# A change to a kernel

A Trainium2 kernel in raw Bass. Each change is traced through the code before it is run; then its result is given, and at the end why.

## The inputs

From the reference program:

~~~python
kernel_name = 'mk_xattn_seq_d4_seqx_r8_2d4f05'
~~~

The reference program's inputs, by name, type and shape:

~~~text
x: float32 [8, 256, 128]
ctx_768: float32 [8, 64, 96]
L0_xattn_wq1: float32 [128, 1024]
L0_xattn_wk1: float32 [128, 1024]
L0_xattn_wv1: float32 [128, 1024]
L0_xattn_wo1: float32 [1024, 128]
L0_xattn_bo1: float32 [128]
L0_xattn_wq2: float32 [128, 1024]
L0_xattn_wk2: float32 [96, 1024]
L0_xattn_wv2: float32 [96, 1024]
L0_xattn_wo2: float32 [1024, 128]
L0_xattn_bo2: float32 [128]
L0_xattn_w_ff1: float32 [128, 1024]
L0_xattn_b_ff1: float32 [1024]
L0_xattn_w_ff2: float32 [512, 128]
L0_xattn_b_ff2: float32 [128]
L0_xattn_g1: float32 [128]
L0_xattn_b1: float32 [128]
L0_xattn_g2: float32 [128]
L0_xattn_b2: float32 [128]
L0_xattn_g3: float32 [128]
L0_xattn_b3: float32 [128]
L1_xattn_Wq: float32 [128, 128]
L1_xattn_Wk: float32 [128, 96]
L1_xattn_Wv: float32 [128, 96]
L1_xattn_Wo: float32 [128, 128]
L1_xattn_bo: float32 [128]
L2_xattn_pre_w1: float32 [96, 128]
L2_xattn_pre_w2: float32 [128, 128]
L2_xattn_norm_w: float32 [4, 128]
L2_xattn_in_proj_w: float32 [4, 512, 128]
L2_xattn_conv_w: float32 [4, 256, 4]
L2_xattn_conv_b: float32 [4, 256]
L2_xattn_x_proj_w: float32 [4, 40, 256]
L2_xattn_dt_proj_w: float32 [4, 256, 8]
L2_xattn_dt_proj_b: float32 [4, 256]
L2_xattn_A_log: float32 [4, 256, 16]
L2_xattn_D_param: float32 [4, 256]
L2_xattn_out_proj_w: float32 [4, 128, 256]
L2_xattn_final_norm_w: float32 [128]
L3_xattn_ln1_g: float32 [128]
L3_xattn_ln1_b: float32 [128]
L3_xattn_ln2_g: float32 [128]
L3_xattn_ln2_b: float32 [128]
L3_xattn_ln3_g: float32 [128]
L3_xattn_ln3_b: float32 [128]
L3_xattn_Wq1: float32 [128, 1024]
L3_xattn_Wk1: float32 [128, 1024]
L3_xattn_Wv1: float32 [128, 1024]
L3_xattn_Wo1: float32 [1024, 128]
L3_xattn_bo1: float32 [128]
L3_xattn_Wq2: float32 [128, 1024]
L3_xattn_Wk2: float32 [96, 1024]
L3_xattn_Wv2: float32 [96, 1024]
L3_xattn_Wo2: float32 [1024, 128]
L3_xattn_bo2: float32 [128]
L3_xattn_Wff1: float32 [128, 1024]
L3_xattn_bff1: float32 [1024]
L3_xattn_Wff2: float32 [512, 128]
L3_xattn_bff2: float32 [128]
~~~

## The kernel

This version passes the check below. Parts that the changes do not touch are left out, as marked.

~~~python
from contextlib import ExitStack
import concourse.bass as bass
from concourse import mybir
F32 = mybir.dt.float32
F32R = mybir.dt.float32r
ALU = mybir.AluOpType
ACT = mybir.ActivationFunctionType
AX = mybir.AxisListType
P = 128
BATCH, TOKENS, DIM = 8, 256, 128
CTX, CTX_DIM = 64, 96
SEQ = CTX + TOKENS
HEADS = 16
PAIRS = HEADS // 2
FF = 512
STATES, DT_RANK, CONV = 16, 8, 4
INNER = 2
# ... lines 18 to 28 stand in the diff
        def sb(name, shape, dt=F32):
            return ctx.enter_context(nc.sbuf_tensor(name, shape, dt))
        def sem(name):
            return ctx.enter_context(nc.semaphore(name))
        resid = sb("resid", [P, BATCH, SEQ])
        mean_w = sb("mean_w", [P, P])
        ident = sb("ident", [P, P])
        sel = sb("sel", [P, 32, P], F32R)
        ctxT = sb("ctxT", [CTX_DIM, BATCH * CTX])
        small = sb("small", [P, 64])
# ... lines 39 to 43 left out
        bq2 = sb("bq2", [P, PAIRS, 2 * P])
        wv2 = sb("wv2", [P, PAIRS, CTX_DIM])
        bo2 = sb("bo2", [P, PAIRS, 2 * P])
        wf1 = sb("wf1", [P, 2 * FF])
# ... lines 48 to 71 stand in the diff
        CROSS = ("foldm_full foldm_a foldm_d kx_full kx_a kx_d ctxb v_full v_free xb s_full max sub exp sum rinv scaled "
                 "pt_full0 pt_full1 pt_free0 pt_free1 y_full resid")
        FFN = "g_full g_free a_full gelu ff y_full resid"
        LN = "mean cent sq var lnv rstd xhat done"
        ph = {}
        def instances(name, signals, who):
            sems = phase(name, signals)
            for k, (n, folds) in enumerate(who):
                ph[n] = dict(first=(k == 0), seqs=BATCH * k, folds=folds, **sems)
        instances("self", SELF, [("self0", 0), ("self3", PAIRS)])
        instances("cross", CROSS, [("cross0", 0), ("cross1", 16), ("cross3", 24)])
        instances("ff", FFN, [("ff0", 0), ("ff3", 0)])
# ... lines 84 to 93 stand in the diff
               "bo1": 18, "final": 19, "bf01": 20, "bf31": 28}
        def vec(name, n=1, at=0):
            c = VEC[name] + at
# ... lines 97 to 102 left out
        def ln_buffers():
# ... lines 104 to 106 left out
            sq = a.take(4 * BANK).rearrange("p (c t) -> p c t", t=BANK)
            return xn, cent, sq
        def ln_tensor(pe, s, before):
            xn, cent, sq = ln_buffers()
# ... lines 111 to 117 left out
        def ln_scalar(act, s, before=None):
            xn, cent, sq = ln_buffers()
# ... lines 120 to 127 left out
        def ln_vector(dve, s, g, b):
            xn, cent, sq = ln_buffers()
# ... lines 130 to 138 left out
        def fold_pieces(groups):
            cols = HEADS // groups * P
            return [(g, c) for g in range(groups) for c in range(0, cols, BANK)], min(cols, BANK)
        def fold_tensor(pe, a, b, groups, parts, full, freed, past, k):
# ... lines 143 to 145 left out
            for g, c in pieces:
                if k >= 4:
                    pe.wait_ge(freed[k % 2], past // 2 + (k - 4) // 2 + 1)
                at = g * (HEADS // groups * P) + c
# ... lines 150 to 152 left out
        def fold_copy(eng, copy, par, dst, groups, parts, full, freed, past, k, scale):
            pieces, n = fold_pieces(groups)
            dst = dst[:].rearrange("p h c -> p (h c)")
            for g, c in pieces:
                at = g * (HEADS // groups * P) + c
# ... lines 158 to 162 left out
        def act_copy(o, i, scale=1.0):
            return nc.scalar.activation(o, i, ACT.Copy, scale=scale)
        def dve_copy(o, i, scale=1.0):
            return nc.vector.tensor_scalar(o, i, scale, None, ALU.mult) if scale != 1.0 else nc.vector.tensor_copy(o, i)
# ... lines 167 to 289 left out
                def turn(st):
                    q, t = divmod(st, 2)
                    act.wait_ge(s["pt_full1"], nb * STEPS + (st + 1))
                    act_copy(pt[:, q % 2, 2:4, :, t * P:(t + 1) * P], ps[:, 5, :].rearrange("p (i j t) -> p i j t", i=2, j=2)).then_inc(s["pt_free1"], 1)
# ... lines 294 to 330 left out
                def turn(st):
                    q, t = divmod(st, 2)
                    dve.wait_ge(s["pt_full0"], nb * STEPS + (st + 1))
                    dve_copy(pt[:, q % 2, 0:2, :, t * P:(t + 1) * P], ps[:, 4, :].rearrange("p (i j t) -> p i j t", i=2, j=2)).then_inc(s["pt_free0"], 1)
# ... lines 335 to 452 left out
                def turn(t):
                    act.wait_ge(s["pt_full1"], nb * 2 + (t + 1))
                    act_copy(pt[:, 4:8, t * P:(t + 1) * P], ps[:, 5, :].rearrange("p (g t) -> p g t", g=4)).then_inc(s["pt_free1"], 1)
# ... lines 456 to 463 left out
        def cross_vector(dve, s, groups, scale, bias):
# ... lines 465 to 472 left out
            with dve.Fori(0, BATCH) as b:
                nb = b + s["seqs"]
                p, pt = B["p"], B["pt"]
                mx, sm, ri = B["max"], B["sum"], B["rinv"]
# ... lines 477 to 487 left out
                def turn(t):
                    dve.wait_ge(s["pt_full0"], nb * 2 + (t + 1))
                    dve_copy(pt[:, 0:4, t * P:(t + 1) * P], ps[:, 4, :].rearrange("p (g t) -> p g t", g=4)).then_inc(s["pt_free0"], 1)
# ... lines 491 to 497 left out
                nc.vector.scalar_tensor_tensor(tokens(b), ps[:, 6, 0:TOKENS], vec(bias), tokens(b), ALU.add, ALU.add).then_inc(s["resid"], 1)
# ... lines 499 to 520 left out
        def ff_tensor(pe, s, lnp, weights):
# ... lines 522 to 524 left out
            with pe.Fori(0, BATCH) as b:
# ... lines 526 to 535 left out
                for m in range(4):
                    pe.wait_ge(s["ff"], nb * 4 + (m + 5))
                    mm = nc.tensor.matmul(ps[:, 6, 0:TOKENS], wf2[:, m, :], prod[:, m, :], start=(m == 0), stop=(m == 3))
# ... lines 539 to 550 left out
        def ff_vector(dve, s, bias, out_bias):
# ... lines 552 to 555 left out
                dve.sem_inc(s["resid"], 1)
            with dve.Fori(0, BATCH) as b:
                nb = b + s["seqs"]
                for m in range(4):
                    dve.wait_ge(s["gelu"], nb * 4 + (m + 5))
                    dve.wait_ge(s["a_full"], nb * 4 + (2 * (m // 2) + 2))
                    nc.vector.scalar_tensor_tensor(prod[:, m, :], ps[:, 4 + m // 2, (m % 2) * TOKENS:(m % 2 + 1) * TOKENS], vec(bias, 1, m), gel[:, m, :],
                                                   ALU.add, ALU.mult).then_inc(s["ff"], 1)
                dve.wait_ge(s["y_full"], nb + 1)
                nc.vector.scalar_tensor_tensor(tokens(b), ps[:, 6, 0:TOKENS], vec(out_bias), tokens(b), ALU.add, ALU.add).then_inc(s["resid"], 1)
# ... lines 566 to 594 stand in the diff
            pe.wait_ge(*PREV)
# ... lines 596 to 792 stand in the diff
                pe.wait_ge(fin["sq"], c + 1)
                nc.tensor.matmul(ps[:, c, :], mean_w[:], sq[:, c, :], start=True, stop=True).then_inc(fin["ms"], 1)
        def final_scalar(act):
            sq = arena[:, 0:4 * BANK].rearrange("p (c t) -> p c t", t=BANK)
            act.wait_ge(*DONE)
            for c in range(4):
                nc.scalar.activation(sq[:, c, :].rearrange("p (a t) -> p a t", a=2), tokens(2 * c, 2), ACT.Square).then_inc(fin["sq"], 1)
# ... lines 800 to 809 left out
        self0, cross0, ff0, cross1 = ph["self0"], ph["cross0"], ph["ff0"], ph["cross1"]
        self3, cross3, ff3 = ph["self3"], ph["cross3"], ph["ff3"]
# ... lines 812 to 816 left out
        def _(sp):
# ... lines 818 to 832 left out
            for dst, n in ((wk2, "wk2_1"), (wv2, "wv2_1")):
                sp.dma_start(dst[:].rearrange("p g c -> p (g c)")[:, 0:CTX_DIM], ins[n]).then_inc(ld["cross1"], 16)
            for dst, n in ((bq2, "bq2_1"), (bo2, "bo2_1")):
                sp.dma_start(dst[:], ins[n]).then_inc(ld["cross1"], 16)
            sp.wait_ge(*resid_done(ff0))
            for dst, n in ((wf1, "wf1_3"), (wf2, "wf2_3")):
                sp.dma_start(dst[:], ins[n]).then_inc(ld["ff3"], 16)
# ... lines 840 to 849 stand in the diff
            sp.wait_ge(ld["out"], BATCH * 16)
        @block.gpsimd
        def _(pool):
            nc.gpsimd.memset(mean_w[:], 1.0 / DIM).then_inc(const["mean"], 1)
            nc.gpsimd.memset(ident[:], 0.0).then_inc(const["pool"], 1)
# ... lines 855 to 861 stand in the diff
                nc.gpsimd.affine_select(out=selt, in_=selt, compare_op=ALU.not_equal, fill=1.0, base=-32 * k,
                                        pattern=[[-1, 32], [0, P]], channel_multiplier=1).then_inc(const["pool"], 1)
            self_pool(pool, self0, ph["ln01"])
# ... lines 865 to 870 left out
        def _(act):
# ... lines 872 to 887 left out
            ff_scalar(act, ff3, ph["ln33"], "bf31")
        @block.vector
        def _(dve):
# ... lines 891 to 897 stand in the diff
            cross_vector(dve, cross0, PAIRS, 0.125, "bo02")
            ln_vector(dve, ph["ln03"], "g03", "b03")
            ff_vector(dve, ff0, "bf01", "bf02")
# ... lines 901 to 919 left out
            cross_tensor(pe, cross1, 1, resid_done(ff0), (ld["cross1"], 64))
# ... lines 921 to 929 left out
def _layouts(i):
# ... lines 931 to 966 left out
                           "L1_xattn_bo", "L2_xattn_final_norm_w"]):
        v[:, k] = f[n]
    v[:, 20:28] = f[a + "b_ff1"].reshape(8, P).T
# ... lines 970 to 995 stand in the diff
    import concourse.bacc as bacc
    from concourse import mybir as mb_
# ... lines 998 to 1007 left out
~~~

## The check

Each version is built for the chip and then run in the instruction-level simulator with its race detector on. The run must end, and the outputs must be finite and agree with the reference within bounds. A version can fail by a data race, a semaphore race, a deadlock, NaN or inf, wrong values, a read of memory that it has not written, or a refusal by the build. The simulator fills memory that was never written with NaN and refuses most reads of bytes that still belong to an earlier tile.

## Change 1, to the kernel above

~~~diff
--- before.py
+++ after.py
@@ -18,11 +18,14 @@
 LAYERS = 4
 EPS = 1e-5
 BANK = 512
+ARENA = 19203
+SEL_AT = 12288
 QUADS = HEADS // 4
 STEPS = 2 * QUADS
-W_IN, W_X, W_DT, W_OUT = 0, 512, 704, 960
-W_CONV, W_CONVB, W_DTB, W_ALOG, W_D, W_NORM = 1216, 1224, 1226, 1228, 1260, 1262
-W_COLS = 1263
+W_DT, W_X_COLS = 192, 448
+V_ALOG, V_CONVB, V_D, V_NORM, V_COLS = 0, 32, 34, 36, 37
+DEEP = 4
+SPLIT = 6
 def program(nc, ins, out):
     ctx = ExitStack()
     with ctx:
@@ -48,24 +51,32 @@
         wf2 = sb("wf2", [P, 4, P])
         pre1 = sb("pre1", [CTX_DIM, P])
         pre2 = sb("pre2", [P, P])
-        mcur = sb("mcur", [P, W_COLS])
-        nega = sb("nega", [P, INNER * STATES])
+        conv_w = sb("conv_w", [P, CONV, 2 * P])
+        w_z = sb("w_z", [P, 2 * P])
+        w_x = sb("w_x", [P, W_X_COLS])
+        w_o = sb("w_o", [P, 2 * P])
+        mvec = sb("mvec", [P, LAYERS * V_COLS])
+        nega = sb("nega", [P, LAYERS * 2 * STATES])
+        nega_cur = sb("nega_cur", [P, 2, 2 * STATES])
+        x2 = sb("x2", [P, 2, SEQ], F32R)
         m1 = sb("m1", [P, HEADS, P])
         m2 = sb("m2", [CTX_DIM, HEADS, P])
         vo2 = sb("vo2", [CTX_DIM, HEADS, P])
-        arena = sb("arena", [P, 20800])
+        raw_w = m1[:].rearrange("p h c -> p (h c)")[:, 0:2 * P]
+        raw_taps = m1[:].rearrange("p h c -> p (h c)")[:, 2 * P:2 * P + CONV * 2 * P].rearrange("p (k c) -> p k c", k=CONV)
+        arena = sb("arena", [P, ARENA])
         class Arena:
             def __init__(self):
                 self.at = 0
             def take(self, cols, parts=P):
                 a = arena[0:parts, self.at:self.at + cols]
                 self.at += cols
-                assert self.at <= 20800, self.at
+                assert self.at <= ARENA, self.at
                 return a
         ps = ctx.enter_context(nc.psum_tensor("ps", [P, 8, BANK], F32))
         def phase(name, signals):
             return {x: sem(f"{name}_{x}") for x in signals.split()}
-        ld = phase("ld", "x self0 cross0 ff0 small pre cross1 self3 cross3 ff3 mamba out")
+        ld = phase("ld", "x self0 cross0 ff0 small pre cross1 self3 cross3 ff3 mvec out")
         const = phase("const", "pool mean ident sel self_zero")
         SELF = ("fold_full fold_free xb kq kq0 kq1 s_full max exp rinv scaled misc_full misc_free "
                 "pt_full0 pt_full1 pt_free0 pt_free1 av ot fold_done")
@@ -84,10 +95,9 @@
         ln = phase("ln", LN)
         for k, n in enumerate(("ln01", "ln02", "ln03", "ln31", "ln32", "ln33")):
             ph[n] = dict(k=4 * k, ready=(ln["done"], 4 * k + 4), **ln)
-        mb = phase("mamba", "pre_full pre_e pre_l pre_s pre_t pre_done w_loaded nega0 nega "
-                            "sq ms lnv rs hn xz xev conv xsil_e xsil_c xsil_l xsil_s xi z_full zsil_e zsil_c zsil_l zsil_s z "
-                            "xd_full x96 hi x2 zdt_full abs relu e l series c s1 s2 dt u "
-                            "bfull cfull da cev dbu h hc yfull y0 yg o_full resid")
+        mb = phase("mamba", "pre_full pre_e pre_l pre_s pre_t pre_done raw w_z w_x w_o fold nega0 nega "
+                            "sq ms lnv rs hn conv cv xe xc xl xs xi z_full z ze zc zl zg zs xd_full x96 hi x2 "
+                            "zdt_full a_cur abs e l c q s1 s2 s3 dt u bfull cfull da cev dbu h hc yfull y0 yg o_full resid")
         fin = phase("fin", "sq ms lnv rs xn")
         VEC = {"g01": 0, "b01": 1, "g02": 2, "b02": 3, "g03": 4, "b03": 5, "bo01": 6, "bo02": 7, "bf02": 8,
                "g31": 9, "b31": 10, "g32": 11, "b32": 12, "g33": 13, "b33": 14, "bo31": 15, "bo32": 16, "bf32": 17,
@@ -566,29 +576,64 @@
         def mamba_buffers():
             a = Arena()
             B = {}
-            def two(name, cols=SEQ):
-                B[name] = a.take(2 * cols).rearrange("p (i t) -> p i t", i=2)
-            for n in ("cv", "e", "xi", "ze", "zs", "c", "r", "a", "dt", "u", "y"):
+            def two(name, sets=1):
+                B[name] = a.take(sets * 2 * SEQ).rearrange("p (s i t) -> p s i t", s=sets, i=2)
+            for n in ("ex", "ez", "cv", "c", "a", "y"):
                 two(n)
-            two("xpad", CONV - 1 + SEQ)
-            for n in ("sq", "rs", "hn"):
+            for n in ("xi", "zs", "dt", "u"):
+                two(n, 2)
+            for n in ("da", "h", "hc"):
+                two(n, DEEP)
+            B["csb"] = a.take(DEEP * SEQ).rearrange("p (s t) -> p s t", s=DEEP)
+            for n in ("sq", "rs", "x96"):
                 B[n] = a.take(SEQ)
-            B["x96"] = a.take(SEQ)
-            B["csb"] = a.take(2 * SEQ).rearrange("p (s t) -> p s t", s=2)
-            for n in ("da", "h", "hc"):
-                B[n] = a.take(2 * 2 * SEQ).rearrange("p (s t) -> p s t", s=2)
-            B["pe"] = a.take(BATCH * CTX)
-            B["pl"] = a.take(BATCH * CTX)
+            B["hn"] = a.take(CONV - 1 + SEQ)
+            B["pe"] = whole(B["h"], 0)[:, 0:BATCH * CTX]
+            B["pl"] = whole(B["h"], 1)[:, 0:BATCH * CTX]
             return B
-        x2 = sb("x2", [P, SEQ], F32R)
+        def whole(t, k=0):
+            return t[:, k, :, :].rearrange("p i t -> p (i t)")
         s = mb
         PREV = (ph["cross1"]["resid"], 2 * BATCH + 1)
-        def each(t, i):
-            return t[:, i, :]
-        def whole(t):
-            return t.rearrange("p i t -> p (i t)")
-        def front_ps():
-            return ps[:, 6:8, 0:SEQ]
+        ps_dbu = ps[:, 0:2, :].rearrange("p k c -> p (k c)")[:, 0:2 * SEQ]
+        ps_b = ps[:, 2, 0:SEQ]
+        ps_c = ps[:, 3, 0:SEQ]
+        ps_y = ps[:, 4:6, 0:SEQ]
+        ps_front = ps[:, 6:8, 0:SEQ]
+        def layer_vector(l, c, n=1):
+            return mvec[:, bass.ds(l * V_COLS + c, n)]
+        def slot_of(b):
+            return resid[:, bass.ds(b, 1), :].rearrange("p a t -> p (a t)")
+        def mamba_loop(eng, front, states, new_layer=None):
+            for n in range(STATES):
+                front(n, 0, 0, 0)
+            states(0, SPLIT, 0, 0, 0, None, (1, 0, 1))
+            def turn(l, b, last):
+                k = b if isinstance(b, int) else 0
+                g = l * BATCH + b
+                def unit(j):
+                    if isinstance(b, int) and k + j >= BATCH:
+                        return None if last else (g + j, l + 1, k + j - BATCH)
+                    return g + j, l, b + j
+                return g, unit(1), unit(2)
+            def run(l, b, par, last):
+                g, one, two = turn(l, b, last)
+                if new_layer is not None and one is not None and isinstance(b, int) and b == BATCH - 2 and not last:
+                    new_layer(l + 1)
+                states(SPLIT, STATES, g, l, par, None, one)
+                if one is not None:
+                    states(0, SPLIT, one[0], one[1], 1 - par, (g, l, b), two)
+                else:
+                    states(0, SPLIT, None, None, 1 - par, (g, l, b), None)
+            def layer(l, last):
+                with eng.Fori(0, BATCH // 2 - 1) as q:
+                    run(l, q * 2, 0, last)
+                    run(l, q * 2 + 1, 1, last)
+                run(l, BATCH - 2, 0, last)
+                run(l, BATCH - 1, 1, last)
+            with eng.Fori(0, LAYERS - 1) as l:
+                layer(l, False)
+            layer(LAYERS - 1, True)
         def mamba_tensor(pe):
             B = mamba_buffers()
             pe.wait_ge(ld["pre"], 32)
@@ -596,197 +641,270 @@
             nc.tensor.matmul(ps[:, 6, :], pre1[:], ctxT[:], start=True, stop=True).then_inc(s["pre_full"], 1)
             pe.wait_ge(s["pre_t"], 1)
             nc.tensor.matmul(ps[:, 7, :], pre2[:], B["pe"], start=True, stop=True).then_inc(s["pre_full"], 1)
-            with pe.Fori(0, LAYERS) as l:
-                with pe.Fori(0, BATCH) as b:
-                    g = l * BATCH + b
-                    pe.wait_ge(s["w_loaded"], l * 16 + 16)
+            def front(n, g, l, p):
+                if n == 0:
                     pe.wait_ge(s["sq"], g + 1)
-                    nc.tensor.matmul(ps[:, 6, 0:SEQ], mean_w[:], B["sq"], start=True, stop=True).then_inc(s["ms"], 1)
-                    pe.wait_ge(s["hn"], g + 1)
-                    for m in range(2):
-                        mm = nc.tensor.matmul(ps[:, 6 + m, 0:SEQ], mcur[:, W_IN + m * P:W_IN + (m + 1) * P], B["hn"], start=True, stop=True)
-                    mm.then_inc(s["xz"], 1)
-                    pe.wait_ge(s["xev"], g + 1)
-                    for m in range(2):
-                        mm = nc.tensor.matmul(ps[:, 6 + m, 0:SEQ], mcur[:, W_IN + (2 + m) * P:W_IN + (3 + m) * P], B["hn"], start=True, stop=True)
-                    mm.then_inc(s["z_full"], 1)
+                    nc.tensor.matmul(ps_front[:, 0, :], mean_w[:], B["sq"], start=True, stop=True).then_inc(s["ms"], 1)
+                if 2 <= n < 6:
+                    i, k = divmod(2 * (n - 2), CONV)
+                    if n == 2:
+                        pe.wait_ge(s["hn"], g + 1)
+                        pe.wait_ge(s["fold"], l + 1)
+                    for k in (k, k + 1):
+                        mm = nc.tensor.matmul(ps_front[:, i, :], conv_w[:, k, i * P:(i + 1) * P], B["hn"][:, k:k + SEQ], start=(k == 0), stop=(k == CONV - 1))
+                    if k == CONV - 1:
+                        mm.then_inc(s["conv"], 1)
+                if n in (6, 7):
+                    i = n - 6
+                    if i == 0:
+                        pe.wait_ge(s["w_z"], l * 16 + 16)
+                    pe.wait_ge(s["cv"], g * 2 + i + 1)
+                    nc.tensor.matmul(ps_front[:, i, :], w_z[:, i * P:(i + 1) * P], B["hn"][:, CONV - 1:], start=True, stop=True).then_inc(s["z_full"], 1)
+                if n == 9:
+                    pe.wait_ge(s["w_x"], l * 16 + 16)
+                    pe.wait_ge(s["z"], g + 1)
                     pe.wait_ge(s["xi"], g + 1)
-                    pe.wait_ge(s["z"], g + 1)
                     for i in range(2):
-                        mm = nc.tensor.matmul(ps[0:96, 6, 0:SEQ], mcur[:, W_X + 96 * i:W_X + 96 * (i + 1)], each(B["xi"], i), start=(i == 0), stop=(i == 1))
+                        mm = nc.tensor.matmul(ps_front[0:96, 0, :], w_x[:, 96 * i:96 * (i + 1)], B["xi"][:, p, i, :], start=(i == 0), stop=(i == 1))
                     mm.then_inc(s["xd_full"], 1)
+                if n == 10:
                     pe.wait_ge(s["x96"], g + 1)
-                    pe.wait_ge(s["hi"], g + 1)
                     for i in range(2):
-                        mm = nc.tensor.matmul(ps[:, 6 + i, 0:SEQ], mcur[0:96, W_DT + i * P:W_DT + (i + 1) * P], B["x96"][0:96, :], start=True, stop=True)
+                        mm = nc.tensor.matmul(ps_front[:, i, :], w_x[:, W_DT + i * P:W_DT + (i + 1) * P], B["x96"], start=True, stop=True)
                     mm.then_inc(s["zdt_full"], 1)
+            def broadcast_b(n, g, p):
+                if n == 0:
                     pe.wait_ge(s["x2"], g + 1)
-                    def reduce(n):
-                        pe.wait_ge(s["hc"], g * STATES + (n + 3))
-                        for i in range(2):
-                            mm = nc.tensor.matmul(ps[:, 4 + i, 0:SEQ], ident[:], B["hc"][:, n % 2, i * SEQ:(i + 1) * SEQ],
-                                                  start=(n == 0), stop=(n == STATES - 1), skip_group_check=True)
-                        mm.then_inc(s["yfull"], 1)
-                    for n in range(STATES):
-                        pe.wait_ge(s["dbu"], g * STATES + (n + 1))
-                        nc.tensor.matmul(ps[:, 2, 0:SEQ], sel[0:96, n, :], x2[0:96, :], start=True, stop=True).then_inc(s["bfull"], 1)
-                        pe.wait_ge(s["cev"], g * STATES + (n + 1))
-                        nc.tensor.matmul(ps[:, 3, 0:SEQ], sel[0:96, STATES + n, :], x2[0:96, :], start=True, stop=True).then_inc(s["cfull"], 1)
-                        if n:
-                            reduce(n - 1)
-                    reduce(STATES - 1)
+                pe.wait_ge(s["dbu"], g * STATES + (n + 1))
+                nc.tensor.matmul(ps_b, sel[0:96, n, :], x2[0:96, p, :], start=True, stop=True).then_inc(s["bfull"], 1)
+            def broadcast_c(n, g, p):
+                pe.wait_ge(s["cev"], g * STATES + (n + 1))
+                nc.tensor.matmul(ps_c, sel[0:96, STATES + n, :], x2[0:96, p, :], start=True, stop=True).then_inc(s["cfull"], 1)
+            def reduce(n, g):
+                if n == 0:
+                    pe.wait_ge(s["y0"], g * 2 + 2)
+                pe.wait_ge(s["hc"], g * STATES + (n + DEEP + 1))
+                for i in range(2):
+                    mm = nc.tensor.matmul(ps_y[:, i, :], ident[:], B["hc"][:, n % DEEP, i, :], start=(n == 0), stop=(n == STATES - 1), skip_group_check=True)
+                mm.then_inc(s["yfull"], 1)
+            def back(n, g, l, more):
+                if n < 2:
+                    reduce(STATES - 2 + n, g)
+                if n == 4:
+                    pe.wait_ge(s["w_o"], l * 16 + 16)
                     pe.wait_ge(s["yg"], g + 1)
+                    if more:
+                        pe.wait_ge(s["cev"], (g + 1) * STATES + (n + 2))
                     for i in range(2):
-                        mm = nc.tensor.matmul(ps[:, 6, 0:SEQ], mcur[:, W_OUT + i * P:W_OUT + (i + 1) * P], each(B["y"], i), start=(i == 0), stop=(i == 1))
+                        mm = nc.tensor.matmul(ps_c, w_o[:, i * P:(i + 1) * P], B["y"][:, 0, i, :], start=(i == 0), stop=(i == 1))
                     mm.then_inc(s["o_full"], 1)
+                if n == 5 and more:
+                    pe.wait_ge(s["resid"], g + (BATCH + 1))
+            def states(lo, hi, g, l, p, before, ahead):
+                for n in range(lo, hi):
+                    if g is not None:
+                        if n == 0:
+                            broadcast_b(0, g, p)
+                            broadcast_c(0, g, p)
+                        if n + 1 < STATES:
+                            broadcast_b(n + 1, g, p)
+                    if before is not None:
+                        back(n, before[0], before[1], g is not None)
+                    if g is not None:
+                        if n >= 2:
+                            reduce(n - 2, g)
+                        for m in () if n == 4 and before is not None else (5, 6) if n == 5 and before is not None else (n + 1,) if n + 1 < STATES else ():
+                            broadcast_c(m, g, p)
+                    if ahead is not None:
+                        front(n, ahead[0], ahead[1], (p + 1) % 2)
+            mamba_loop(pe, front, states)
         def mamba_scalar(act):
             B = mamba_buffers()
             act.wait_ge(s["pre_full"], 1)
             nc.scalar.activation(B["pe"], ps[:, 6, :], ACT.Exp, scale=-1.0).then_inc(s["pre_e"], 1)
+            act.wait_ge(ld["mvec"], 16)
+            nc.scalar.activation(nega[:], mvec[:].rearrange("p (l c) -> p l c", c=V_COLS)[:, :, V_ALOG:V_ALOG + 2 * STATES], ACT.Exp).then_inc(s["nega0"], 1)
             act.wait_ge(s["pre_l"], 1)
             nc.scalar.activation(B["pl"], B["pe"], ACT.Ln).then_inc(s["pre_s"], 1)
             act.wait_ge(s["pre_s"], 1)
             nc.scalar.activation(B["pl"], B["pl"], ACT.Exp, scale=-1.0).then_inc(s["pre_s"], 1)
-            with act.Fori(0, LAYERS) as l:
-                act.wait_ge(s["w_loaded"], l * 16 + 16)
-                nc.scalar.activation(nega[:], mcur[:, W_ALOG:W_ALOG + INNER * STATES], ACT.Exp).then_inc(s["nega0"], 1)
-                with act.Fori(0, BATCH) as b:
-                    g = l * BATCH + b
-                    act.wait_ge(s["resid"], g + 1)
-                    nc.scalar.activation(B["sq"], resid[:, bass.ds(b, 1), :].rearrange("p a t -> p (a t)"), ACT.Square).then_inc(s["sq"], 1)
+            act.wait_ge(s["nega"], 1)
+            def front(n, g, l, p):
+                ex, ez, a = (whole(B[x]) for x in ("ex", "ez", "a"))
+                if n == 1:
                     act.wait_ge(s["ms"], g + 1)
-                    nc.scalar.activation(B["rs"], ps[:, 6, 0:SEQ], ACT.Ln, bias=EPS).then_inc(s["lnv"], 1)
+                    nc.scalar.activation(B["rs"], ps_front[:, 0, :], ACT.Ln, bias=EPS).then_inc(s["lnv"], 1)
                     act.wait_ge(s["lnv"], g + 1)
                     nc.scalar.activation(B["rs"], B["rs"], ACT.Exp, scale=-0.5).then_inc(s["rs"], 1)
-                    act.wait_ge(s["xz"], g + 1)
-                    act_copy(B["xpad"][:, :, CONV - 1:], front_ps()).then_inc(s["xev"], 1)
-                    act.wait_ge(s["z_full"], g + 1)
-                    nc.scalar.activation(B["ze"], front_ps(), ACT.Exp, scale=-1.0).then_inc(s["zsil_e"], 1)
-                    act.wait_ge(s["conv"], g * 8 + 8)
-                    nc.scalar.activation(whole(B["e"]), whole(B["cv"]), ACT.Exp, scale=-1.0).then_inc(s["xsil_e"], 1)
-                    act.wait_ge(s["zsil_c"], g + 1)
-                    nc.scalar.activation(whole(B["ze"]), whole(B["ze"]), ACT.Ln).then_inc(s["zsil_l"], 1)
-                    act.wait_ge(s["xsil_c"], g + 1)
-                    nc.scalar.activation(whole(B["e"]), whole(B["e"]), ACT.Ln).then_inc(s["xsil_l"], 1)
-                    act.wait_ge(s["zsil_l"], g + 1)
-                    nc.scalar.activation(whole(B["ze"]), whole(B["ze"]), ACT.Exp, scale=-1.0).then_inc(s["zsil_s"], 1)
-                    act.wait_ge(s["xsil_l"], g + 1)
-                    nc.scalar.activation(whole(B["e"]), whole(B["e"]), ACT.Exp, scale=-1.0).then_inc(s["xsil_s"], 1)
+                if n == 6:
+                    act.wait_ge(s["cv"], g * 2 + 2)
+                    nc.scalar.activation(ex, whole(B["cv"]), ACT.Exp, scale=-1.0).then_inc(s["xe"], 1)
+                if n == 7:
+                    act.wait_ge(s["xc"], g + 1)
+                    nc.scalar.activation(ex, ex, ACT.Ln).then_inc(s["xl"], 1)
+                    act.wait_ge(s["xl"], g + 1)
+                    nc.scalar.activation(ex, ex, ACT.Exp, scale=-1.0).then_inc(s["xs"], 1)
+                if n == 9:
+                    act.wait_ge(s["z"], g + 1)
+                    nc.scalar.activation(ez, whole(B["zs"], p), ACT.Exp, scale=-1.0).then_inc(s["ze"], 1)
                     act.wait_ge(s["xd_full"], g + 1)
-                    act_copy(x2[0:96, :], ps[0:96, 6, 0:SEQ]).then_inc(s["hi"], 1)
-                    act_copy(B["x96"][0:96, :], ps[0:96, 6, 0:SEQ]).then_inc(s["x96"], 1)
+                    act_copy(B["x96"][0:96, :], ps_front[0:96, 0, :]).then_inc(s["x96"], 1)
+                if n == 13:
+                    act.wait_ge(s["zc"], g + 1)
+                    nc.scalar.activation(ez, ez, ACT.Ln).then_inc(s["zl"], 1)
+                if n == 14:
+                    act.wait_ge(s["zl"], g + 1)
+                    nc.scalar.activation(ez, ez, ACT.Exp, scale=-1.0).then_inc(s["zg"], 1)
+                if n == 11:
                     act.wait_ge(s["zdt_full"], g + 1)
-                    for i in range(2):
-                        nc.scalar.activation(each(B["a"], i), ps[:, 6 + i, 0:SEQ], ACT.Abs, bias=mcur[:, W_DTB + i:W_DTB + i + 1]).then_inc(s["abs"], 1)
-                    for i in range(2):
-                        nc.scalar.activation(each(B["r"], i), ps[:, 6 + i, 0:SEQ], ACT.Relu, bias=mcur[:, W_DTB + i:W_DTB + i + 1]).then_inc(s["relu"], 1)
-                    act.wait_ge(s["abs"], g * 2 + 2)
-                    nc.scalar.activation(whole(B["e"]), whole(B["a"]), ACT.Exp, scale=-1.0).then_inc(s["e"], 1)
+                    nc.scalar.activation(B["a"][:, 0], ps_front, ACT.Abs).then_inc(s["abs"], 1)
+                    act.wait_ge(s["abs"], g + 1)
+                    nc.scalar.activation(ex, a, ACT.Exp, scale=-1.0).then_inc(s["e"], 1)
+                if n == 12:
                     act.wait_ge(s["e"], g + 1)
-                    nc.scalar.activation(whole(B["a"]), whole(B["e"]), ACT.Ln, bias=1.0).then_inc(s["l"], 1)
-                    act.wait_ge(s["dt"], g + 1)
-                    act.wait_ge(s["nega"], l + 1)
-                    for n in range(STATES):
+                    nc.scalar.activation(a, ex, ACT.Ln, bias=1.0).then_inc(s["l"], 1)
+            def states(lo, hi, g, l, p, before, ahead):
+                for n in range(lo, hi):
+                    if g is not None:
+                        if n == 0:
+                            act.wait_ge(s["a_cur"], g + 1)
+                            act.wait_ge(s["dt"], g + 1)
                         act.wait_ge(s["h"], g * STATES + (n + 1))
                         for i in range(2):
-                            e = nc.scalar.activation(B["da"][:, n % 2, i * SEQ + 1:(i + 1) * SEQ], B["dt"][:, i, 1:SEQ], ACT.Exp,
-                                                     scale=nega[:, i * STATES + n:i * STATES + n + 1])
+                            e = nc.scalar.activation(B["da"][:, n % DEEP, i, 1:SEQ], B["dt"][:, p, i, 1:SEQ], ACT.Exp,
+                                                     scale=nega_cur[:, p, i * STATES + n:i * STATES + n + 1])
                         e.then_inc(s["da"], 1)
                         act.wait_ge(s["cfull"], g * STATES + (n + 1))
                         act.wait_ge(s["hc"], g * STATES + (n + 1))
-                        act_copy(B["csb"][:, n % 2, :], ps[:, 3, 0:SEQ]).then_inc(s["cev"], 1)
+                        act_copy(B["csb"][:, n % DEEP, :], ps_c).then_inc(s["cev"], 1)
+                    if ahead is not None:
+                        front(n, ahead[0], ahead[1], (p + 1) % 2)
+            mamba_loop(act, front, states)
         def mamba_vector(dve):
             B = mamba_buffers()
             dve.wait_ge(s["pre_e"], 1)
             nc.vector.tensor_scalar(B["pe"], B["pe"], 1e19, 1.0, ALU.min, ALU.add).then_inc(s["pre_l"], 1)
+            dve.wait_ge(s["nega0"], 1)
+            nc.vector.tensor_scalar(nega[:], nega[:], -1.0, None, ALU.mult).then_inc(s["nega"], 1)
             dve.wait_ge(s["pre_s"], 2)
             nc.vector.tensor_tensor(B["pe"], ps[:, 6, :], B["pl"], ALU.mult).then_inc(s["pre_t"], 1)
             dve.wait_ge(s["pre_full"], 2)
+            nc.vector.memset(B["hn"][:, 0:CONV - 1], 0.0).then_inc(s["pre_done"], 1)
+            nc.vector.memset(B["x96"][96:P, :], 1.0).then_inc(s["pre_done"], 1)
+            nc.vector.memset(B["da"][:, :, :, 0:1], 0.0).then_inc(s["pre_done"], 1)
             dve_copy(resid[:, :, 0:CTX], ps[:, 7, :].rearrange("p (b j) -> p b j", j=CTX)).then_inc(s["pre_done"], 1)
-            nc.vector.memset(B["xpad"][:, :, 0:CONV - 1], 0.0).then_inc(s["pre_done"], 1)
-            for k in range(2):
-                nc.vector.memset(B["da"][:, k, :].rearrange("p (i t) -> p i t", i=2)[:, :, 0:1], 0.0).then_inc(s["pre_done"], 1)
             dve.wait_ge(s["pre_done"], 4)
-            for c, n in ((s["resid"], 1), (s["dbu"], 1), (s["h"], 2)):
+            for c, n in ((s["resid"], BATCH), (s["dbu"], 1), (s["h"], DEEP), (s["y0"], 2)):
                 dve.sem_inc(c, n)
-            dbu = ps[:, 0:2, :].rearrange("p k c -> p (k c)")[:, 0:2 * SEQ]
-            with dve.Fori(0, LAYERS) as l:
-                dve.wait_ge(s["nega0"], l + 1)
-                nc.vector.tensor_scalar(nega[:], nega[:], -1.0, None, ALU.mult).then_inc(s["nega"], 1)
-                with dve.Fori(0, BATCH) as b:
-                    g = l * BATCH + b
-                    seq = resid[:, bass.ds(b, 1), :].rearrange("p a t -> p (a t)")
-                    cv, xi, e, a, r, c, dt, u, y, zs, ze = (B[n] for n in ("cv", "xi", "e", "a", "r", "c", "dt", "u", "y", "zs", "ze"))
+            def front(n, g, l, p, slot):
+                ex, ez, a, c, cv = (whole(B[x]) for x in ("ex", "ez", "a", "c", "cv"))
+                if n == 1:
                     dve.wait_ge(s["rs"], g + 1)
-                    nc.vector.scalar_tensor_tensor(B["hn"], seq, mcur[:, W_NORM:W_NORM + 1], B["rs"], ALU.mult, ALU.mult).then_inc(s["hn"], 1)
-                    dve.wait_ge(s["xev"], g + 1)
-                    for k in range(CONV):
-                        for i in range(2):
-                            w = mcur[:, W_CONV + i * CONV + k:W_CONV + i * CONV + k + 1]
-                            x = B["xpad"][:, i, k:k + SEQ]
-                            if k == 0:
-                                nc.vector.tensor_scalar(each(cv, i), x, w, mcur[:, W_CONVB + i:W_CONVB + i + 1], ALU.mult, ALU.add).then_inc(s["conv"], 1)
-                            else:
-                                dve.wait_ge(s["conv"], g * 8 + (2 * k + i - 1))
-                                nc.vector.scalar_tensor_tensor(each(cv, i), x, w, each(cv, i), ALU.mult, ALU.add).then_inc(s["conv"], 1)
-                    dve.wait_ge(s["zsil_e"], g + 1)
-                    nc.vector.tensor_scalar(whole(ze), whole(ze), 1e19, 1.0, ALU.min, ALU.add).then_inc(s["zsil_c"], 1)
-                    dve.wait_ge(s["xsil_e"], g + 1)
-                    nc.vector.tensor_scalar(whole(e), whole(e), 1e19, 1.0, ALU.min, ALU.add).then_inc(s["xsil_c"], 1)
-                    dve.wait_ge(s["zsil_s"], g + 1)
-                    nc.vector.tensor_tensor(zs, front_ps(), ze, ALU.mult).then_inc(s["z"], 1)
-                    dve.wait_ge(s["xsil_s"], g + 1)
-                    nc.vector.tensor_tensor(whole(xi), whole(cv), whole(e), ALU.mult).then_inc(s["xi"], 1)
+                    nc.vector.scalar_tensor_tensor(B["hn"][:, CONV - 1:], slot_of(slot), layer_vector(l, V_NORM), B["rs"], ALU.mult, ALU.mult).then_inc(s["hn"], 1)
+                if n in (4, 6):
+                    i = (n - 4) // 2
+                    dve.wait_ge(s["conv"], g * 2 + (i + 1))
+                    nc.vector.tensor_scalar(B["cv"][:, 0, i, :], ps_front[:, i, :], layer_vector(l, V_CONVB + i), None, ALU.add).then_inc(s["cv"], 1)
+                if n == 7:
+                    dve.wait_ge(s["xe"], g + 1)
+                    nc.vector.tensor_scalar(ex, ex, 1e19, 1.0, ALU.min, ALU.add).then_inc(s["xc"], 1)
+                if n == 8:
+                    dve.wait_ge(s["z_full"], g * 2 + 2)
+                    dve_copy(B["zs"][:, p], ps_front).then_inc(s["z"], 1)
+                if n == 10:
+                    dve.wait_ge(s["x96"], g + 1)
+                    dve_copy(x2[0:96, p, :], B["x96"][0:96, :]).then_inc(s["hi"], 1)
                     dve.wait_ge(s["hi"], g + 1)
-                    dve.wait_ge(s["x96"], g + 1)
-                    nc.vector.tensor_tensor(x2[32:64, :], B["x96"][32:64, :], x2[32:64, :], ALU.subtract).then_inc(s["x2"], 1)
+                    nc.vector.tensor_tensor(x2[32:64, p, :], B["x96"][32:64, :], x2[32:64, p, :], ALU.subtract).then_inc(s["x2"], 1)
+                if n == 11:
+                    dve.wait_ge(s["ze"], g + 1)
+                    nc.vector.tensor_scalar(ez, ez, 1e19, 1.0, ALU.min, ALU.add).then_inc(s["zc"], 1)
+                if n == 12:
                     dve.wait_ge(s["e"], g + 1)
-                    nc.vector.tensor_scalar(whole(c), whole(e), 1.0, -1.0, ALU.add, ALU.add).then_inc(s["c"], 1)
-                    nc.vector.scalar_tensor_tensor(whole(cv), whole(e), -0.5, whole(e), ALU.mult, ALU.mult).then_inc(s["series"], 1)
+                    nc.vector.tensor_scalar(c, ex, 1.0, -1.0, ALU.add, ALU.add).then_inc(s["c"], 1)
+                    nc.vector.scalar_tensor_tensor(cv, ex, -0.5, ex, ALU.mult, ALU.mult).then_inc(s["q"], 1)
+                if n == 13:
+                    dve.wait_ge(s["l"], g + 1)
                     dve.wait_ge(s["c"], g + 1)
-                    dve.wait_ge(s["l"], g + 1)
-                    nc.vector.tensor_tensor(whole(c), whole(a), whole(c), ALU.subtract).then_inc(s["s1"], 1)
+                    nc.vector.tensor_tensor(c, a, c, ALU.subtract).then_inc(s["s1"], 1)
+                    dve.wait_ge(s["q"], g + 1)
                     dve.wait_ge(s["s1"], g + 1)
-                    dve.wait_ge(s["series"], g + 1)
-                    nc.vector.scalar_tensor_tensor(whole(c), whole(c), 0.0, whole(cv), ALU.min, ALU.max).then_inc(s["s2"], 1)
-                    dve.wait_ge(s["s2"], g * 2 + 1)
-                    nc.vector.tensor_tensor(whole(c), whole(c), whole(e), ALU.add).then_inc(s["s2"], 1)
-                    dve.wait_ge(s["s2"], g * 2 + 2)
-                    dve.wait_ge(s["relu"], g * 2 + 2)
-                    nc.vector.tensor_tensor(whole(dt), whole(c), whole(r), ALU.add).then_inc(s["dt"], 1)
-                    dve.wait_ge(s["dt"], g + 1)
-                    nc.vector.tensor_tensor(whole(u), whole(dt), whole(xi), ALU.mult).then_inc(s["u"], 1)
-                    dve.wait_ge(s["u"], g + 1)
-                    for n in range(STATES):
+                    nc.vector.scalar_tensor_tensor(c, c, 0.0, cv, ALU.min, ALU.max).then_inc(s["s2"], 1)
+                    dve_copy(nega_cur[:, p, :], nega[:, bass.ds(l * 2 * STATES, 2 * STATES)]).then_inc(s["a_cur"], 1)
+                if n == 14:
+                    dve.wait_ge(s["s3"], g + 1)
+                    nc.vector.scalar_tensor_tensor(B["dt"][:, p], ps_front, 0.0, B["c"][:, 0], ALU.max, ALU.add).then_inc(s["dt"], 1)
+            def back(n, g, l, p, slot):
+                if n == 3:
+                    dve.wait_ge(s["yfull"], g * STATES + (STATES + DEEP))
+                    for i in range(2):
+                        nc.vector.scalar_tensor_tensor(B["y"][:, 0, i, :], B["xi"][:, p, i, :], layer_vector(l, V_D + i), ps_y[:, i, :], ALU.mult, ALU.add)\
+                            .then_inc(s["y0"], 1)
+                if n == 5:
+                    dve.wait_ge(s["o_full"], g + 1)
+                    nc.vector.tensor_tensor(slot_of(slot), slot_of(slot), ps_c, ALU.add).then_inc(s["resid"], 1)
+            def states(lo, hi, g, l, p, before, ahead):
+                for n in range(lo, hi):
+                    if before is not None:
+                        back(n, before[0], before[1], (p + 1) % 2, before[2])
+                    if g is not None:
+                        if n == 0:
+                            dve.wait_ge(s["u"], g + 1)
                         dve.wait_ge(s["bfull"], g * STATES + (n + 1))
-                        dve.wait_ge(s["h"], g * STATES + (n + 2))
-                        nc.vector.tensor_tensor(dbu.rearrange("p (i t) -> p i t", i=2), u, ps[:, 2:3, 0:SEQ].to_broadcast([P, 2, SEQ]), ALU.mult).then_inc(s["dbu"], 1)
+                        dve.wait_ge(s["h"], g * STATES + (n + DEEP))
+                        nc.vector.tensor_tensor(ps_dbu.rearrange("p (i t) -> p i t", i=2), B["u"][:, p], ps_b.unsqueeze(1).to_broadcast([P, 2, SEQ]),
+                                                ALU.mult).then_inc(s["dbu"], 1)
                         dve.wait_ge(s["dbu"], g * STATES + (n + 2))
                         dve.wait_ge(s["da"], g * STATES + (n + 1))
                         dve.wait_ge(s["hc"], g * STATES + (n + 1))
-                        nc.vector.tensor_tensor_scan(B["h"][:, n % 2, :], B["da"][:, n % 2, :], dbu, 0.0, ALU.mult, ALU.add).then_inc(s["h"], 1)
-                    dve.wait_ge(s["yfull"], g * STATES + (STATES + 2))
-                    for i in range(2):
-                        nc.vector.scalar_tensor_tensor(each(y, i), each(xi, i), mcur[:, W_D + i:W_D + i + 1], ps[:, 4 + i, 0:SEQ], ALU.mult, ALU.add).then_inc(s["y0"], 1)
-                    dve.wait_ge(s["y0"], g * 2 + 2)
-                    nc.vector.tensor_tensor(whole(y), whole(y), whole(zs), ALU.mult).then_inc(s["yg"], 1)
-                    dve.wait_ge(s["o_full"], g + 1)
-                    nc.vector.tensor_tensor(seq, seq, ps[:, 6, 0:SEQ], ALU.add).then_inc(s["resid"], 1)
+                        nc.vector.tensor_tensor_scan(whole(B["h"], n % DEEP), whole(B["da"], n % DEEP), ps_dbu, 0.0, ALU.mult, ALU.add).then_inc(s["h"], 1)
+                    if ahead is not None:
+                        front(n, ahead[0], ahead[1], (p + 1) % 2, ahead[2])
+            mamba_loop(dve, lambda n, g, l, p: front(n, g, l, p, 0), states)
         def mamba_pool(pool):
             B = mamba_buffers()
-            pool.sem_inc(s["hc"], 2)
-            pool.sem_inc(s["yfull"], 2)
-            pool.sem_inc(s["cev"], 1)
-            with pool.Fori(0, LAYERS) as l:
-                with pool.Fori(0, BATCH) as b:
-                    g = l * BATCH + b
-                    for n in range(STATES):
-                        pool.wait_ge(s["h"], g * STATES + (n + 3))
+            for c, n in ((s["hc"], DEEP), (s["yfull"], DEEP), (s["cev"], 1)):
+                pool.sem_inc(c, n)
+            def fold(l):
+                pool.wait_ge(s["raw"], l * 32 + 32)
+                nc.gpsimd.tensor_tensor(conv_w[:], raw_taps, raw_w.unsqueeze(1).to_broadcast([P, CONV, 2 * P]), ALU.mult).then_inc(s["fold"], 1)
+            def front(n, g, l, p, slot):
+                if n == 0:
+                    pool.wait_ge(s["resid"], g + 1)
+                    nc.gpsimd.tensor_tensor(B["sq"], slot_of(slot), slot_of(slot), ALU.mult).then_inc(s["sq"], 1)
+                if n == 8:
+                    pool.wait_ge(s["xs"], g + 1)
+                    nc.gpsimd.tensor_tensor(whole(B["xi"], p), whole(B["cv"]), whole(B["ex"]), ALU.mult).then_inc(s["xi"], 1)
+                if n == 13:
+                    pool.wait_ge(s["s2"], g + 1)
+                    nc.gpsimd.tensor_tensor(whole(B["c"]), whole(B["c"]), whole(B["ex"]), ALU.add).then_inc(s["s3"], 1)
+                if n == 14:
+                    pool.wait_ge(s["dt"], g + 1)
+                    nc.gpsimd.tensor_tensor(whole(B["u"], p), whole(B["dt"], p), whole(B["xi"], p), ALU.mult).then_inc(s["u"], 1)
+                if n == 15:
+                    pool.wait_ge(s["zg"], g + 1)
+                    nc.gpsimd.tensor_tensor(whole(B["zs"], p), whole(B["zs"], p), whole(B["ez"]), ALU.mult).then_inc(s["zs"], 1)
+            def back(n, g, p):
+                if n == 3:
+                    pool.wait_ge(s["y0"], g * 2 + 4)
+                    pool.wait_ge(s["zs"], g + 1)
+                    nc.gpsimd.tensor_tensor(whole(B["y"]), whole(B["y"]), whole(B["zs"], p), ALU.mult).then_inc(s["yg"], 1)
+            def states(lo, hi, g, l, p, before, ahead):
+                for n in range(lo, hi):
+                    if before is not None:
+                        back(n, before[0], (p + 1) % 2)
+                    if g is not None:
+                        pool.wait_ge(s["h"], g * STATES + (n + DEEP + 1))
                         pool.wait_ge(s["cev"], g * STATES + (n + 2))
                         pool.wait_ge(s["yfull"], g * STATES + (n + 1))
-                        nc.gpsimd.tensor_tensor(B["hc"][:, n % 2, :].rearrange("p (i t) -> p i t", i=2), B["h"][:, n % 2, :].rearrange("p (i t) -> p i t", i=2),
-                                                B["csb"][:, n % 2:n % 2 + 1, :].to_broadcast([P, 2, SEQ]), ALU.mult).then_inc(s["hc"], 1)
-        DONE = (mb["resid"], LAYERS * BATCH + 1)
+                        nc.gpsimd.tensor_tensor(B["hc"][:, n % DEEP], B["h"][:, n % DEEP], B["csb"][:, n % DEEP:n % DEEP + 1, :].to_broadcast([P, 2, SEQ]),
+                                                ALU.mult).then_inc(s["hc"], 1)
+                    if ahead is not None:
+                        front(n, ahead[0], ahead[1], (p + 1) % 2, ahead[2])
+            fold(0)
+            pool.wait_ge(s["pre_done"], 4)
+            mamba_loop(pool, lambda n, g, l, p: front(n, g, l, p, 0), states, fold)
+        DONE = (mb["resid"], (LAYERS + 1) * BATCH)
         def final_tensor(pe):
             sq = arena[:, 0:4 * BANK].rearrange("p (c t) -> p c t", t=BANK)
             for c in range(4):
@@ -840,10 +958,25 @@
             sp.wait_ge(cross1["foldm_full"], 24)
             for dst, n in ((wk2, "wk2_3"), (bq2, "bq2_3"), (wv2, "wv2_3"), (bo2, "bo2_3")):
                 sp.dma_start(dst[:], ins[n]).then_inc(ld["cross3"], 16)
-            sp.wait_ge(mb["pre_done"], 4)
-            with sp.Fori(0, LAYERS) as l:
-                sp.wait_ge(mb["resid"], l * BATCH + 1)
-                sp.dma_start(mcur[:], ins["mamba"][bass.ds(l, 1), :, :].rearrange("a p c -> p (a c)")).then_inc(mb["w_loaded"], 16)
+            sp.dma_start(mvec[:], ins["mvec"]).then_inc(ld["mvec"], 16)
+            def raw_weights(l):
+                sp.dma_start(raw_w, ins["mraw"][bass.ds(l, 1), :, :].rearrange("a p c -> p (a c)")).then_inc(mb["raw"], 16)
+                sp.dma_start(raw_taps.rearrange("p k c -> p (k c)"), ins["mtaps"][bass.ds(l, 1), :].rearrange("a c -> (a c)").partition_broadcast(P)).then_inc(mb["raw"], 16)
+            def layer_weights(dst, n, l, signal):
+                sp.dma_start(dst[:], ins[n][bass.ds(l, 1), :, :].rearrange("a p c -> p (a c)")).then_inc(signal, 16)
+            raw_weights(0)
+            layer_weights(w_z, "mz", 0, mb["w_z"])
+            layer_weights(w_x, "mx", 0, mb["w_x"])
+            layer_weights(w_o, "mo", 0, mb["w_o"])
+            with sp.Fori(1, LAYERS) as l:
+                sp.wait_ge(mb["fold"], l)
+                raw_weights(l)
+                sp.wait_ge(mb["z_full"], l * 2 * BATCH)
+                layer_weights(w_z, "mz", l, mb["w_z"])
+                sp.wait_ge(mb["zdt_full"], l * BATCH)
+                layer_weights(w_x, "mx", l, mb["w_x"])
+                sp.wait_ge(mb["o_full"], l * BATCH)
+                layer_weights(w_o, "mo", l, mb["w_o"])
             with sp.Fori(0, BATCH) as b:
                 sp.wait_ge(ff3["resid"], b + (BATCH + 2))
                 sp.dma_start(out[:, bass.ds(b, 1), :], resid[:, bass.ds(b, 1), CTX:SEQ]).then_inc(ld["out"], 16)
@@ -855,7 +988,7 @@
             pool.wait_ge(const["pool"], 1)
             nc.gpsimd.affine_select(out=ident[:], in_=ident[:], compare_op=ALU.not_equal, fill=1.0, base=0,
                                     pattern=[[-1, P]], channel_multiplier=1).then_inc(const["ident"], 1)
-            selt = arena[:, 16704:20800].rearrange("p (n c) -> p n c", c=P)
+            selt = arena[:, SEL_AT:SEL_AT + 32 * P].rearrange("p (n c) -> p n c", c=P)
             nc.gpsimd.memset(selt, 0.0).then_inc(const["pool"], 1)
             for k in range(2):
                 pool.wait_ge(const["pool"], 2 + k)
@@ -891,7 +1024,7 @@
             dve.wait_ge(ld["x"], 16)
             dve.wait_ge(ld["small"], 16)
             dve.wait_ge(const["pool"], 4)
-            dve_copy(sel[:], arena[:, 16704:20800].rearrange("p (n c) -> p n c", c=P)).then_inc(const["sel"], 1)
+            dve_copy(sel[:], arena[:, SEL_AT:SEL_AT + 32 * P].rearrange("p (n c) -> p n c", c=P)).then_inc(const["sel"], 1)
             ln_vector(dve, ph["ln01"], "g01", "b01")
             self_vector(dve, self0, "bo01")
             ln_vector(dve, ph["ln02"], "g02", "b02")
@@ -970,26 +1103,28 @@
     v[:, 28:36] = f[c + "bff1"].reshape(8, P).T
     m["vectors"] = v
     L = "L2_xattn_"
-    w = np.zeros((LAYERS, P, W_COLS), np.float32)
-    w[:, :, W_IN:W_IN + 512] = f[L + "in_proj_w"].transpose(0, 2, 1)
+    w_in = f[L + "in_proj_w"].transpose(0, 2, 1)
+    m["mraw"], m["mz"] = w_in[:, :, :2 * P], w_in[:, :, 2 * P:]
+    m["mtaps"] = f[L + "conv_w"].transpose(0, 2, 1).reshape(LAYERS, CONV * 2 * P)
     xp = f[L + "x_proj_w"]
     bc = xp[:, DT_RANK:].transpose(0, 2, 1).reshape(LAYERS, 2, P, 32)
     dt = xp[:, :DT_RANK].transpose(0, 2, 1).reshape(LAYERS, 2, P, DT_RANK)
+    w = np.zeros((LAYERS, P, W_X_COLS), np.float32)
+    o = np.zeros((LAYERS, P, 2 * P), np.float32)
+    v = np.zeros((P, LAYERS, V_COLS), np.float32)
     for i in range(2):
-        at = W_X + 96 * i
+        at, ch = 96 * i, slice(i * P, (i + 1) * P)
         w[:, :, at:at + 32] = bc[:, i]
         w[:, :, at + 32:at + 64] = bc[:, i]
         w[:, :, at + 64:at + 72] = dt[:, i]
-        w[:, :, W_OUT + i * P:W_OUT + (i + 1) * P] = f[L + "out_proj_w"].transpose(0, 2, 1)[:, i * P:(i + 1) * P]
-        ch = slice(i * P, (i + 1) * P)
-        w[:, :, W_CONV + i * CONV:W_CONV + (i + 1) * CONV] = f[L + "conv_w"][:, ch]
-        w[:, :, W_CONVB + i] = f[L + "conv_b"][:, ch]
-        w[:, :, W_DTB + i] = f[L + "dt_proj_b"][:, ch]
-        w[:, :, W_ALOG + i * STATES:W_ALOG + (i + 1) * STATES] = f[L + "A_log"][:, ch]
-        w[:, :, W_D + i] = f[L + "D_param"][:, ch]
-    w[:, 64:72, W_DT:W_DT + 256] = f[L + "dt_proj_w"].transpose(0, 2, 1)
-    w[:, :, W_NORM] = f[L + "norm_w"]
-    m["mamba"] = w
+        o[:, :, ch] = f[L + "out_proj_w"].transpose(0, 2, 1)[:, ch]
+        v[:, :, V_CONVB + i] = f[L + "conv_b"][:, ch].T
+        v[:, :, V_ALOG + i * STATES:V_ALOG + (i + 1) * STATES] = f[L + "A_log"][:, ch].transpose(1, 0, 2)
+        v[:, :, V_D + i] = f[L + "D_param"][:, ch].T
+    w[:, 64:72, W_DT:] = f[L + "dt_proj_w"].transpose(0, 2, 1)
+    w[:, 96, W_DT:] = f[L + "dt_proj_b"]
+    v[:, :, V_NORM] = f[L + "norm_w"].T
+    m["mx"], m["mo"], m["mvec"] = w, o, v.reshape(P, LAYERS * V_COLS)
     return {k: np.ascontiguousarray(a) for k, a in m.items()}
 def kernel(**inputs):
     import numpy as np
~~~

### Trace

1. Hunks in order.
- Constants: ARENA 19203, SEL_AT 12288, DEEP 4, SPLIT 6.
- Tensors: `mcur` splits into `conv_w`, `w_z`, `w_x`, `w_o`, `mvec`; `nega_cur` is new; `x2` gets two sets; `raw_w` and `raw_taps` alias `m1`.
- Semaphores: the mamba list is rewritten.
- `mamba_buffers`: four-deep `da/h/hc/csb`, two sets of `xi/zs/dt/u`.
- `mamba_loop`: unit g's states interleave with the front of the next unit, on five engines.
- SP: per-layer raw and weight loads; the wait `pre_done >= 4` goes.
- `selt` moves to column 12288. Host packing changes.

2. Space. The arena takes 6·640 = 3840, then 4·1280 = 5120 (8960), then 3·2560 = 7680 (16640), csb 1280 (17920), three of 320 (18880), and hn 323, which gives 19203. The assert holds exactly. Per partition, the old group `mcur`+`nega`+`x2`+`arena` is 5052+128+1280+83200 = 89660 B. The new group is 4096+1024+1792+1024+592+512+256+2560+76812 = 88668 B, which is less. Mamba signals go from 55 to 60; with the other printed lists the total stays below the 256 on the core, of which some are reserved. The arena use of the self phase is left out, so its assert and its overlap with `selt` cannot be traced.

3. Do the raw loads land in `m1` while it is in use? SP passes `foldm_full >= 24` first. Cross matrices by shape are `m2` and `vo2` with CTX_DIM rows, while `m1` with 128 rows fits the self phase, finished before cross1. The lines naming its users are left out; nothing printed contradicts this.

4. Raw buffer reuse. SP waits `fold >= l` before `raw_weights(l)`; `fold(l-1)` raises it to l. The read is over. Pool waits `raw >= 32l+32`, the full amount of both DMAs. `w_z` waits `z_full >= 16l`, which is all 8·2 increments of the layers before; `w_x` waits `8l`, `w_o` waits `8l`. These three close.

5. Start-up. DVE memsets hn, x96 rows 96..127 and the `da` zero columns after `pre_full >= 2`, which follows PREV. `pe` and `pl` live in `h` slots 0 and 1, and the scan writes them later on DVE after `pre_t`. Pool waits `pre_done >= 4`. Row 96 of `w_x` carries the dt bias against the ones in x96. The initial credits are resid 8, dbu 1, h 4, y0 2, hc 4, yfull 4, cev 1.

6. Is there a cycle around the shared bank 3? For back unit g, PE at n=4 waits `cev >= (g+1)*16+6`, which is one credit plus evacuations 0..4. `broadcast_c(4)` was issued at n=3, so this can be met. It also waits `yg >= g+1`: Pool at n=3 needs y0 from DVE at n=3, which needs `yfull >= 16g+20`, the sixteen reductions, and the last two are PE's at n=0 and 1. `reduce(0)` at n=2 waits for that y0, and DVE can reach it because `broadcast_b(3)` goes out earlier at PE's n=2. Then DVE's n=5 adds ps_c, and PE's n=5 waits `resid >= g+9` before `broadcast_c(5)` and `(6)`. No cycle shows.

7. Buffer reuse in the front. ex: Pool reads it at n=13, DVE waits `s3` at 14, and ACT's next ex write waits on later `cv`. ez: Pool reads it at n=15; ACT's next write comes at its n=9, after an `hc` wait covering state 5 of the next unit, which Pool issued later. That is an ordinary semaphore path, though it leans on Pool finishing n=15 first; for these whole-tile operations each core touches only its own partitions. ps_front bank 6: the mean matmul waits `sq`, which Pool issues after it waited `dt`. These hold.

8. `conv_w` has one copy. Who orders its rewrite? Pool runs `new_layer(l + 1)` in `run(l, 6)`, before `states(SPLIT, STATES, ...)`. The last layer-l reader is the front of unit (l,7). `turn` gives (l,7) as `two` in `run(l, 5)`, so its front steps 0..5 run in that run's `states(0, SPLIT, ...)`, beside states 0..5 of unit (l,6).

9. PE reads `conv_w` at front n=2,3 (i=0) and n=4,5 (i=1). At n=5 the code gives k=2,3 of i=1. Let G be the number of (l,6), so G=6 for l=0. PE's order at n=5 is: `broadcast_b(6)`, wait `resid`, `reduce(3)`, `broadcast_c(5)`, `broadcast_c(6)`, then `front(5)` with two matmuls reading `conv_w[:, 2:4, 128:256]`, ending in `conv`.

10. What has Pool waited for when it reaches `fold(1)`? Its last state is n=5 of G:
- `h >= 16G+10`: four credits and scans 0..5. Scan 5 needs `bfull` of state 5, issued at PE's n=4. Before it DVE waited `conv >= 2*7+1` at front n=4, which covers only i=0; the i=1 wait is at front n=6.
- `cev >= 16G+7`: evacuations 0..5. Evacuation 5 follows `broadcast_c(5)`, which is before `front(5)`.
- `yfull >= 16G+6`: reductions 0 and 1 of G.
- `yg` is Pool's own increment, and its front has no step between 1 and 7.

PE completes matmuls in program order, so `broadcast_c(5)` proves `front(4)` finished, hence k=0,1 of i=1. It proves nothing of `front(5)`.

11. Could `raw >= 64` supply the missing order? SP issues `raw_weights(1)` once `fold >= 1`, near the start of layer 0. For later l it follows `o_full >= 8(l-1)` of the previous SP iteration, again long before. Before `raw_weights(l+1)` SP has not waited on unit (l,7)'s conv. So `fold(l+1)` writes all of `conv_w` with no path from the last two conv matmuls of (l,7).

12. Is it only formal? After evacuation 5, Pool does one hc multiply of 640 elements, then folds. PE does `broadcast_c(6)`, which waits for the same evacuation, then two fp32 matmuls of 320 columns. The distances are similar and nothing fixes the winner. The Trainium skill's architecture page states that engines run independently and are ordered only through semaphores. The same pattern recurs at l=0,1,2. The opposite direction is fine, since PE waits `fold >= l+1` at n=2.

13. Weighing. The buffer counts, credits and weight loads balance, and no build fault shows. The one open pair is Pool's `fold(l+1)` write of `conv_w` against PE's front-5 conv reads for the last sequence of the layer, first met at G=6 of layer 0. A race detector that follows semaphore order should report it; values would probably stay right if PE wins. The unseen self-phase arena use is a smaller doubt. The forecast is a data race.

Verdict before the run: it fails with a data race (chance of passing: 27 in 100).

### Result

The version failed with a data race.

~~~text
RaceCondition: Single-core race (core 0)
WRITE(conv_w) without proper synchronization with prior op READ(conv_w) which is PE instruction #2349, but this WRITE is only synchronized with PE instructions through #2347.
Prior Instruction I-7054 :  PE Matmult out=[dt.float32@ps_set+3584:[[4096, 128], [1, 320]]] in=[dt.float32@arena_set+18882:[[19203, 128], [1, 320]], dt.float32@conv_w_set+640:[[1024, 128], [1, 128]]] start_tensor_calc=False stop_tensor_calc=False tile_size=(128, 128) tile_position=(0, 0) 
Current Instruction I-652 :  PL TensorTensor wait:S[mamba_raw]>=R[Pool_tmp_649] out=[dt.float32@conv_w_set:[[1024, 128], [1, 1024]]] in=[dt.float32@m1_set+256:[[2048, 128], [1, 1024]], dt.float32@m1_set:[[2048, 128], [0, 4], [1, 256]]] op=AluOpType.mult  update:S[mamba_fold]++1
Prior Instruction Traceback:
  File 
~~~

## Trying a fix

Steps 8 to 11 found it. The message's `conv_w_set+640` is k=2, i=1 and `arena_set+18882` is `hn` column 2: a `front(5)` read, PE instruction #2349, while Pool's `fold` is ordered only through #2347. The repair needs `conv` of the old layer's last unit before the write.

~~~diff
--- before.py
+++ after.py
@@ -868,4 +868,5 @@
             def fold(l):
                 pool.wait_ge(s["raw"], l * 32 + 32)
+                pool.wait_ge(s["conv"], l * 2 * BATCH)
                 nc.gpsimd.tensor_tensor(conv_w[:], raw_taps, raw_w.unsqueeze(1).to_broadcast([P, CONV, 2 * P]), ALU.mult).then_inc(s["fold"], 1)
             def front(n, g, l, p, slot):
~~~

`conv` rises twice per unit, so `l * 2 * BATCH` covers every earlier layer's reads. The first call waits for zero. No deadlock shows: PE's `front(5)` needs only `hc`, `cev` and `resid` steps reachable from Pool's work through state 5, which precedes `fold`. PE starts the next layer's conv after `fold`, so the later increments are ordered. The left-out self3 phase, numerical bounds and code not reached before this failure remain the main risks. Chance of passing: 83 in 100.

The patched version passed the check.

The run confirms that the added wait orders every reader of the old layer before `fold`. It cures the fault: `fold` can no longer overlap the last conv matmuls of the old layer. One forecast word is wrong: PE's `front(5)` "needs only `hc`, `cev` and `resid` steps". `broadcast_b(6)` before it also waits `dbu >= 16G+7`, which DVE's state 5 meets, so no deadlock follows. The patched version was not run on a chip.

## Why change 1 failed

The rule comes from the code and the message: the write of `conv_w` needs a semaphore path from every earlier read of it, and `raw` does not prove the old layer's last conv reads. Before the change, SP's reload of `mcur` waited `resid >= l * BATCH + 1`, which includes the old layer's last unit.

A chip could be harmed: the Trainium skill's architecture page says engines run in parallel, ordered only through semaphores, and calls unsynchronised access to the same memory a real hazard. New taps could enter (l,7)'s last two products; which engine wins there was not run.

The trace in hindsight. The forecast was right. Steps 8 to 11 decided it, and their counts hold.

Step 6 is false where it says DVE reaches y0 "because `broadcast_b(3)` goes out earlier at PE's n=2". DVE's `back(3)` comes before its wait for state 3, so of the `broadcast_b` calls it needs none past `broadcast_b(2)`, sent at PE's n=1. The absence of a cycle still holds. Step 1 is false where it puts `mamba_loop` "on five engines": only PE, ACT, DVE and Pool call it, and SP has a load loop of its own. The forecast does not rest on that count.

Step 3 rested on left-out lines for the users of `m1`, and step 2 left the self phase's arena open. The patched version's pass settles both for the simulator, since the patch leaves them alone. Which engine wins on a chip (step 12) was not run.

To carry over. When one engine rewrites a single-copy weight buffer inside a software-pipelined loop, find the last reader in the prefetched unit and check that a semaphore path, direct or through other engines, leads to the write from that read's completion or from a point ordered after it. A wait on the new data's arrival does not cover it unless the engine that issues the load waited for that read first, and a wait on an earlier matmul of the reader does not cover it.
